# A change to a kernel

A Trainium2 kernel in raw Bass. Each change is traced through the code before it is run; then its result is given, and at the end why.

## The inputs

From the reference program:

~~~python
kernel_name = 'mk_xattn_ffn_d2_seqx_r8_3b5448'
~~~

The reference program's inputs, by name, type and shape:

~~~text
x: float32 [4, 256, 512]
ctx_4096: float32 [4, 1601, 512]
L0_xattn_Wq_d: float32 [512, 64]
L0_xattn_W_qk: float32 [64, 512]
L0_xattn_Wkv_d: float32 [512, 32]
L0_xattn_Wv_u: float32 [32, 512]
L0_ffn_weight_q: int32 [512, 512]
L0_ffn_scale: float32 [512, 4]
L0_ffn_zero_point: float32 [512, 4]
L0_ffn_bias: float32 [512]
L1_xattn_Wq: float32 [1536, 512]
L1_xattn_Wk: float32 [384, 512]
L1_xattn_Wv: float32 [384, 512]
L1_xattn_Wo: float32 [512, 1536]
L1_ffn_W: float32 [512, 512]
L1_ffn_b: float32 [512]
L1_ffn_A: float32 [512, 32]
L1_ffn_Bmat: float32 [32, 512]
L1_ffn_LiMEs: float32 [8, 32]
~~~

## The kernel

This version passes the check below. Parts that the changes do not touch are left out, as marked.

~~~python
from contextlib import ExitStack
import concourse.bass as bass
from concourse import mybir
F32 = mybir.dt.float32
F32R = mybir.dt.float32r
I32 = mybir.dt.int32
ALU = mybir.AluOpType
ACT = mybir.ActivationFunctionType
AX = mybir.AxisListType.X
ds = bass.ds
P = 128
BANK = 512
B, T, D = 4, 256, 512
NC = 1601
DC = D // P
TT = T // P
# ... lines 17 to 19 left out
H1, KV1, HD1 = 16, 4, 96
S1 = float(HD1) ** -0.5
G = 4
NG = H0 // G
GC = G * T
QT = GC // P
R, NE = 32, 8
WK = KV1 * HD1
WV = WK + HD0
L1 = T
NK = T + NC
# ... lines 31 to 37 left out
class Chain:
    def __init__(self, engine, sem, per, b=0):
        self.engine, self.sem, self.n = engine, sem, 0
        self.base = b * per + ONE if per else 0
    def mark(self, ins):
        self.n += 1
        ins.then_inc(self.sem, 1)
# ... lines 45 to 47 left out
def layernorm(dve, chain, out, x, st, mv, v, t, u, y, pause=lambda: None, between=lambda: None):
# ... lines 49 to 53 left out
    chain.mark(dve.tensor_scalar(v[:, 0:1], mv[:, 0, 1:2], EPS, None, ALU.add))
    chain.link(dve.bn_aggr(mv[:, 1, :], st[:, 1, :]))
    chain.link(dve.tensor_scalar(v[:, 1:2], mv[:, 1, 1:2], EPS, None, ALU.add))
    chain.link(dve.tensor_scalar(t[:, :].bitcast(I32), v[:, :].bitcast(I32), 1, None, ALU.logical_shift_right))
    chain.link(dve.tensor_scalar(y[:, :].bitcast(I32), t[:, :].bitcast(I32), -1.0, RSQRT_GUESS, ALU.mult, ALU.add))
    for _ in range(3):
        pause()
        chain.link(dve.tensor_tensor(t[:, :], y[:, :], y[:, :], ALU.mult))
        chain.link(dve.scalar_tensor_tensor(u[:, :], t[:, :], -0.5, v[:, :], ALU.mult, ALU.mult))
        chain.link(dve.scalar_tensor_tensor(y[:, :], u[:, :], 1.5, y[:, :], ALU.add, ALU.mult))
    last = None
    for i in range(TT):
        between()
        last = dve.tensor_scalar(out[:, i, :], x[:, i, :], mv[:, i, 0:1], y[:, i:i + 1], ALU.subtract, ALU.mult)
# ... lines 68 to 71 left out
def shift_rows(dve, rows, turned, negid):
    return dve.tensor_tensor(rows.rearrange("p (j m) -> p j m", j=QT),
                             turned.rearrange("p (o m) -> p o m", o=1).broadcast_to([QT, QT, P]),
                             negid[:, :].rearrange("p (j o) -> p j o", o=1).broadcast_to([QT, QT, P]), ALU.mult)
def build(nc, A, out):
    q_scr = nc.dram_tensor("q_scr", (B, 2, H1 * HD1, T), F32, kind="Internal").ap()
    k_scr = nc.dram_tensor("k_scr", (B, 2, KV1 * HD1, NK), F32, kind="Internal").ap()
    v_scr = nc.dram_tensor("v_scr", (B, 2, P, KT1, WK), F32, kind="Internal").ap()
# ... lines 80 to 86 stand in the diff
        ident = sb("ident", [P, P])
        negid = sb("negid", [QT, QT])
        ps = ctx.enter_context(nc.psum_tensor("ps", [P, 8 * BANK], F32))
        ln = {n: sb(f"ln_{n}", s) for n, s in
              (("st", [P, TT, 6]), ("mv", [P, TT, 2]), ("v", [P, TT]), ("t", [P, TT]), ("u", [P, TT]), ("y", [P, TT]))}
        w1T = sb("w1T", [P, DC, D])
        home = [sb(f"home{i}", [P, n], F32R) for i, n in enumerate((NK + 1, 2 * GC, NK + 1))]
        with ExitStack() as early:
            def weight(name, cols, dt=F32R):
                return early.enter_context(nc.sbuf_tensor(name, [P, DC, cols], dt))
            wkvh, wkvl = weight("wkvh", WV + WK), weight("wkvl", WV + WK)
            wqh, wql = weight("wqh", H1 * HD1), weight("wql", H1 * HD1)
            w0T = weight("w0T", D, F32)
            small = {n: early.enter_context(nc.sbuf_tensor(n, shape, F32)) for n, shape in
                     (("bias0", [P, D]), ("wqd", [P, DC, LQ]), ("wqk", [LQ, H0, 3 * HD0]), ("wvu", [P, NG * 2, 2, HD0 + 1]),
                      ("cq", [LQ, T]))}
            context_products(nc, A, ident, negid, ps, ln, home, wkvh, wkvl, wqh, wql, w0T, w1T, *small.values(),
# ... lines 104 to 110 stand in the diff
    TILES = [3, 3, 3, 4]
    NP = len(SIZES)
    N = B * NP
    KB = WK // P
    NW = 4
    F_Q, F_0, F_1, F_O, F_END = 6, 18, 22, 26, 42
    XW = SIZES[-1] + 1
    C0 = 3 * HD0
    with ExitStack() as ctx:
        def sb(name, shape, dt=F32):
            return ctx.enter_context(nc.sbuf_tensor(name, shape, dt))
        def sem(name):
            return ctx.enter_context(nc.semaphore(name))
        cnat = sb("cnat", [P, 3, 3, D])
        ctail = sb("ctail", [P, D])
        xa = sb("xa", [P, TT, D])
        xh, xl = [[home[i][:, 0:DC * XW].rearrange("p (c m) -> p c m", c=DC), sb(name, [P, DC, XW], F32R)]
                  for i, name in ((1, "xh"), (2, "xl"))]
        kst = [home[0][:, 0:4 * XW].rearrange("p (j r m) -> p j r m", j=2, r=2)[:, j] for j in range(2)] +             [sb("kst", [P, 2, XW], F32R)]
# ... lines 130 to 132 left out
        wrow = sb("wrow", [P, NW, D])
        wd = sb("wd", [P, DC, HD0])
        w0i = sb("w0i", [P, DC, D], I32)
        w0s = sb("w0s", [P, DC, D // P])
        w0z = sb("w0z", [P, DC, D // P])
# ... lines 138 to 158 left out
        def groups(n):
# ... lines 160 to 166 left out
            order = [("k", n, 0), ("c", n - 1), ("k", n, 1), ("k", n, 2)]
# ... lines 168 to 174 left out
        def last_reader(g):
            kind = g[0]
# ... lines 177 to 179 left out
        at, count = {}, {"act": 0, "dve": 0}
# ... lines 181 to 184 left out
        order = list(at)
# ... lines 186 to 189 left out
        def read(g):
            return done[last_reader(g)], at[g][1]
# ... lines 192 to 202 left out
        def _(sp):
            def load_w(w):
# ... lines 205 to 215 left out
                else:
                    r, kv = divmod(w - F_O, KV1)
# ... lines 218 to 232 left out
            def store_c(n):
                b, p = divmod(n, NP)
                sp.wait_ge(*read(("c", n)))
# ... lines 236 to 242 left out
            def load_small(n):
                if n == 1:
                    sp.dma_start(w0i[:, :, :], A["L0_ffn_weight_q"].rearrange("(a p) i -> p a i", p=P)).then_inc(w_0, 16)
                    sp.dma_start(w0s[:, :, :], A["L0_ffn_scale"].rearrange("(a p) i -> p a i", p=P)).then_inc(w_0, 16)
                    sp.dma_start(w0z[:, :, :], A["L0_ffn_zero_point"].rearrange("(a p) i -> p a i", p=P)).then_inc(w_0, 16)
                elif n == 2:
                    sp.dma_start(xa[:, :, :], A["x"][0].rearrange("(t p) d -> p t d", p=P)).then_inc(xa_in, 16)
                    sp.dma_start(wqd[:, :, :], A["L0_xattn_Wq_d"].rearrange("(c p) n -> p c n", p=P)).then_inc(w_small, 16)
                    sp.dma_start(bias0[:, :], A["L0_ffn_bias"].rearrange("(a n) -> a n", a=1).to_broadcast([P, D]))\
                        .then_inc(w_small, 16)
                elif n == 3:
                    for r in range(3):
                        sp.dma_start(wqk[:, :, r * HD0:(r + 1) * HD0],
                                     A["L0_xattn_W_qk"].rearrange("l (h e) -> l h e", e=HD0)).then_inc(w_small, 16)
# ... lines 257 to 267 left out
            for n in range(N):
# ... lines 269 to 272 left out
                for j in range(KB):
                    r0 = L1 + p * 3 * P
                    sp.wait_ge(*read(("k", n, j)))
                    sp.dma_start(k_scr[b, :, j * P:(j + 1) * P, r0:r0 + SIZES[p]].rearrange("r p m -> p r m"),
# ... lines 277 to 280 left out
                    load_w(w)
                for t in range(TILES[p]):
                    sp.wait_ge(*read(("v", n, t)))
                    for w in weights_of(n)[t:t + 1]:
                        if w >= F_O:
# ... lines 286 to 292 stand in the diff
                sp.dma_start(v_scr[b, :, :, k0:k0 + 3, :].rearrange("r p k e -> p r (k e)"),
                             vst[:, :, 0:3, :].bitcast(F32).rearrange("p r k e -> p r (k e)")).then_inc(v_st, 16)
                if TILES[p] == 4:
                    m = rows_in(n, 3)
                    sp.dma_start(v_scr[b, :, 0:m, KT1 - 1, :].rearrange("r p e -> p r e"), vst[0:m, :, 3, :].bitcast(F32))\
# ... lines 298 to 307 left out
        def _(pool):
            ready = Chain(pool, const, 0)
            ready.link(pool.memset(ident[:, :], 0.0))
            ready.link(pool.affine_select(out=ident[:, :], in_=ident[:, :], compare_op=ALU.not_equal, fill=1.0,
# ... lines 312 to 317 left out
            ready.link(pool.memset(negid[:, :], 0.0))
# ... lines 319 to 321 left out
        def _(pe):
            def open_bank(g):
                n = at[g][0]
                if n >= 4:
                    pe.wait_ge(*read(order[n - 4]))
                return bank_of(g)
            def turn(n):
# ... lines 329 to 331 left out
                pe.wait_ge(ctx_in[s], 16 * sum(1 + (TILES[m % NP] == 4) for m in range(s, n + 1, 3)))
# ... lines 333 to 351 left out
            def keys_of(n, j):
                out = open_bank(("k", n, j))
                if n == 0:
                    pe.wait_ge(*read(("w", j)))
# ... lines 356 to 366 left out
            def values_of(n, t):
                out = open_bank(("v", n, t))
                if n == 0 and t == 0:
                    pe.wait_ge(*read(("w", F_Q - 1)))
# ... lines 371 to 378 left out
            def turn_c(n):
                out = open_bank(("c", n))
                for t in range(TILES[n % NP]):
                    pe.wait_ge(*read(("v", n, t)))
# ... lines 383 to 394 left out
            def latent_queries():
                out = open_bank(("cq",))
                pe.wait_ge(*read(("x", 1)))
# ... lines 398 to 421 left out
        def _(act):
            act.dma_start(wd[:, :, :], A["L0_xattn_Wkv_d"].rearrange("(c p) n -> p c n", p=P)).then_inc(w_d, 16)
            def piece_hi(n):
# ... lines 425 to 427 left out
                for half in range(2):
                    act.wait_ge(tp, DC * n + 2 * half + 2)
                    src = ps[:, 2 * half * BANK:(2 * half + 2) * BANK].rearrange("p (c m) -> p c m", c=2)
                    act.copy(xh[n % 2][:, 2 * half:2 * half + 2, 0:k], src[:, :, 0:k]).then_inc(xh_done, 1)
            def weight(w):
                src = bank_of(("w", w)).rearrange("p (c m) -> p c m", c=DC)
                if w < F_0:
# ... lines 435 to 437 left out
                    act.copy(dst, src).then_inc(w_hi, 1)
                elif w < F_1:
                    act.wait_ge(*turned(("w", w)))
                    act.copy(w0T[:, :, (w - F_0) * P:(w - F_0 + 1) * P], src).then_inc(done["act"], 1)
                elif w >= F_O:
# ... lines 443 to 445 left out
                    act.copy(wo_out[:, w % 2, 0, :], bank_of(("w", w))[0:HD1, :]).then_inc(w_hi, 1)
            def keys_hi(n, j):
# ... lines 448 to 450 left out
                act.copy(kst[j][:, 0, 0:SIZES[n % NP]], bank_of(("k", n, j))[:, 0:SIZES[n % NP]]).then_inc(k_hi, 1)
            def values_hi(n, t):
# ... lines 453 to 456 left out
                act.copy(vst[0:m, 0, t, :], bank_of(("v", n, t))[0:m, HD0:WV]).then_inc(v_hi, 1)
            def c_copy(n):
# ... lines 459 to 461 left out
                act.copy(cs[:, 0:SIZES[n % NP]], bank_of(("c", n))[0:C0, 0:SIZES[n % NP]]).then_inc(c_hi, 1)
            for n in range(N + 1):
                for g in groups(n):
                    if g[0] == "w":
                        weight(g[1])
                        if g[1] == 0:
                            piece_hi(0)
                            act.wait_ge(w_d, 16)
                            act.copy(wkvh[:, :, WK:WK + HD0], wd[:, :, :]).then_inc(wd_hi, 1)
# ... lines 471 to 480 left out
                    elif g[0] == "cq":
                        act.wait_ge(*turned(g))
                        act.copy(cq[:, :], bank_of(g)[0:LQ, 0:T]).then_inc(done["act"], 1)
# ... lines 484 to 486 left out
        def _(dve):
# ... lines 488 to 502 left out
            def weight(w):
                src = bank_of(("w", w)).rearrange("p (c m) -> p c m", c=DC)
                if w < F_0:
# ... lines 506 to 510 left out
                    dve.tensor_tensor(lo, src, hi, ALU.subtract).then_inc(done["dve"], 1)
                elif F_1 <= w < F_O:
                    dve.wait_ge(*turned(("w", w)))
                    dve.tensor_copy(w1T[:, :, (w - F_1) * P:(w - F_1 + 1) * P], src).then_inc(done["dve"], 1)
                elif w >= F_O:
                    dve.wait_ge(w_hi, F_0 + w - F_O + 1)
                    dve.tensor_tensor(wo_out[:, w % 2, 1, :], bank_of(("w", w))[0:HD1, :], wo_out[:, w % 2, 0, :],
                                      ALU.subtract).then_inc(done["dve"], 1)
# ... lines 519 to 537 left out
            def group(n, g):
                if g[0] == "w":
                    weight(g[1])
                    if g[1] == 0:
                        piece_lo(0)
                        dve.wait_ge(wd_hi, 1)
                        dve.tensor_tensor(wkvl[:, :, WK:WK + HD0], wd[:, :, :], wkvh[:, :, WK:WK + HD0],
                                          ALU.subtract).then_inc(wd_lo, 1)
# ... lines 546 to 563 left out
def latent_attention_and_ffn(nc, A, ident, negid, ps, ln, home, wkvh, wkvl, wqh, wql, w0T, bias0, wqd, wqk, wvu, cq,
                             cst_scr, cv_scr, q_scr, k_scr, v_scr, x_scr):
    S = B * NG
# ... lines 567 to 571 left out
    NI = QT * len(cuts)
# ... lines 573 to 575 left out
    NQ, NKL = H1 * HD1 // T, -(-WK // T)
# ... lines 577 to 579 left out
    with ExitStack() as ctx:
        def sb(name, shape, dt=F32):
            return ctx.enter_context(nc.sbuf_tensor(name, shape, dt))
        def sem(name):
            return ctx.enter_context(nc.semaphore(name))
# ... lines 585 to 616 left out
        def maxima(s, first, end):
# ... lines 618 to 686 left out
        at, order, count = {}, [], {"act": 0, "dve": 0}
# ... lines 688 to 695 left out
        def read(g):
            return (row_done, g[1] + 1) if g[0] == "row" else (done[last_reader(g)], at[g][1])
# ... lines 698 to 702 left out
        def _(sp):
# ... lines 704 to 710 left out
            def load_rows(b, dst, sem):
                sp.dma_start(dst, A["x"][b].rearrange("(t p) d -> p t d", p=P)).then_inc(sem, 16)
            def store_x(e):
                sp.wait_ge(xn_done, 2 * e + 2)
                sp.dma_start(x_scr[e], x[:, e % 2, :, :].rearrange("p a d -> p (a d)")).then_inc(x1_st, 16)
            def store_qkv(e):
                for u in range(NU):
                    sp.wait_ge(*read(("q", e, u)))
# ... lines 719 to 729 left out
            def load_first_group():
                sp.wait_ge(s_mm, (B - 1) * NG * KT)
                for part, (dst, k) in enumerate(((home[0], k0_in), (home[2], k0_in))):
                    sp.dma_start(dst[0:HD1, 0:NK].bitcast(F32), k_scr[0, part, 0:HD1, :]).then_inc(k[part], 16)
                    sp.dma_start(home[1][0:HD1, part * GC:(part + 1) * GC].bitcast(F32).rearrange("d (g t) -> d g t", g=G),
                                 q_scr[0, part, 0:G * HD1, :].rearrange("(g d) t -> d g t", g=G)).then_inc(q0_in[part], 16)
# ... lines 736 to 770 left out
        def _(pe):
# ... lines 772 to 803 left out
            def latents(out, e, u):
                if u == 0:
                    pe.wait_ge(*read(("xt", e, 1, 1)))
                if u < NQ + NKL:
                    wh, wl, m0 = (wqh, wql, u * T) if u < NQ else (wkvh, wkvl, (u - NQ) * T)
# ... lines 809 to 822 left out
            def ring_item(g):
                n, out = at[g][0], bank_of(g)
                if n >= RB:
                    pe.wait_ge(*read(order[n - RB]))
                if g[0] == "max":
# ... lines 828 to 830 left out
                    if i == 0 and s < S:
                        pe.wait_ge(*read(("a", b, 2 * grp + 1)))
# ... lines 833 to 858 left out
                elif g[0] == "cq":
                    pe.wait_ge(*read(("xat", g[1], 1)))
                    for c in range(DC):
                        mm = pe.matmul(out[0:LQ, 0:T], wqd[:, c, :], xaT[:, c, :], start=(c == 0), stop=(c == DC - 1))
                elif g[0] == "a":
                    if g[1] and g[2] == 0:
                        pe.wait_ge(*read(("cq", g[1])))
# ... lines 866 to 871 left out
                elif g[0] == "ffn":
                    if g[2] == 0:
                        pe.wait_ge(*read(("xt", g[1], 0, 0)))
                        pe.wait_ge(*read(("xt", g[1], 0, 1)))
# ... lines 876 to 894 left out
        def _(act):
# ... lines 896 to 903 left out
            def copy_o(s):
# ... lines 905 to 907 left out
                act.copy(osb[:, :], bank(OB)).then_inc(o_done, 1)
            def ring_item(g):
# ... lines 910 to 913 left out
                if g[0] == "xat":
                    act.copy(xaT[:, 2 * g[2]:2 * g[2] + 2, :], src.rearrange("p (c m) -> p c m", c=2)).then_inc(done["act"], 1)
                elif g[0] == "cq":
                    act.copy(cq[:, :], src[0:LQ, 0:T]).then_inc(done["act"], 1)
                elif g[0] == "a":
                    act.copy(ast[0:HD1, g[2] * BANK:(g[2] + 1) * BANK], src[0:HD1, :]).then_inc(ahi, 1)
                elif g[0] == "xt":
                    dst = (xth if g[2] else xT)[:, 2 * g[3]:2 * g[3] + 2, :]
                    act.copy(dst, src.rearrange("p (c m) -> p c m", c=2)).then_inc(xth_done if g[2] else done["act"], 1)
                else:
# ... lines 924 to 926 left out
                    act.copy(qst[:, u % 2, 0, 0:width(u)].bitcast(F32R), src[:, 0:width(u)]).then_inc(qhi, 1)
# ... lines 928 to 941 left out
        def _(dve):
# ... lines 943 to 955 left out
            def attended(s, src):
# ... lines 957 to 968 left out
                dve.wait_ge(*read(("raise", s)))
                dve.wait_ge(step_f, chain.n)
                for t in range(TT):
                    xs = x[:, b % 2, t, g * P:(g + 1) * P].rearrange("p (h c e) -> p c h e", h=2, c=2)
# ... lines 973 to 975 left out
            def ring_item(g):
# ... lines 977 to 979 left out
                if g[0] == "max":
# ... lines 981 to 987 left out
                    if i == NI - 1:
                        dve.wait_ge(*read(g))
# ... lines 990 to 992 left out
                elif g[0] == "row":
# ... lines 994 to 997 left out
                    shift_rows(dve, rows, src[0:QT, 0:P], negid).then_inc(row_done, 1)
# ... lines 999 to 1006 left out
                elif g[0] == "a":
                    lo = ast[2 * HD0:3 * HD0, g[2] * BANK:(g[2] + 1) * BANK]
                    dve.wait_ge(ahi, 8 * g[1] + g[2] + 1)
                    dve.tensor_tensor(lo, src[2 * HD0:3 * HD0, :], lo, ALU.subtract).then_inc(done["dve"], 1)
                elif g[0] == "xt":
                    cols = slice(2 * g[3], 2 * g[3] + 2)
                    if g[2] == 0:
                        dve.wait_ge(*turned(g))
                        dve.tensor_copy(xT[:, cols, :], src.rearrange("p (c m) -> p c m", c=2)).then_inc(done["dve"], 1)
                    else:
                        dve.wait_ge(xth_done, 2 * g[1] + g[3] + 1)
                        dve.tensor_tensor(xtl[:, cols, :], src.rearrange("p (c m) -> p c m", c=2), xth[:, cols, :],
                                          ALU.subtract).then_inc(done["dve"], 1)
                elif g[0] == "ffn":
                    _, e, t = g
                    xs = x[:, e % 2, t, :]
                    dve.wait_ge(*turned(g))
                    dve.tensor_tensor(xs, src, xs, ALU.add).then_inc(done["dve"], 1)
                    dve.wait_ge(*read(g))
                    chain.link(dve.tensor_tensor(xs, xs, bias0[:, :], ALU.add))
                    if t == TT - 1:
                        normalise(e, 1)
                else:
                    _, e, u = g
                    n = width(u)
                    dve.wait_ge(qhi, NU * e + u + 1)
                    dve.tensor_tensor(qst[:, u % 2, 1, 0:n].bitcast(F32R), src[:, 0:n], qst[:, u % 2, 0, 0:n], ALU.subtract)\
# ... lines 1034 to 1046 stand in the diff
        def sem(name):
            return ctx.enter_context(nc.semaphore(name))
        kh = [home[0][0:HD1 + QT, :]] + [sb(f"kh{i}", [HD1 + QT, NK + 1], F32R) for i in (1, 2)]
        kl = [home[2][0:HD1, :], sb("kl1", [HD1, NK + 1], F32R)]
        vh = sb("vh", [P, 2, KT, HD1 + 1], F32R)
# ... lines 1052 to 1058 stand in the diff
        xT = sb("xT1", [P, DC, T])
        x = sb("x1", [P, B, TT, D])
        xn = sb("xn1", [P, TT, D])
        o = sb("o1", [P, GC])
        oh = sb("o1h", [HD1, GC], F32R)
        ol = sb("o1l", [HD1, GC], F32R)
        rec = sb("rec1", [P, G * TT])
        pm = sb("pm1", [P, QT, len(cuts)])
        mx = sb("mx1", [P, QT])
# ... lines 1068 to 1070 left out
        z = sb("z", [R, B, T])
        h8all = sb("h8all", [P, B, NE])
        dlall = sb("dlall", [P, B, NE])
        zp = sb("zp", [R + 1, B, T])
        li = sb("li", [NE, R])
        bm = sb("bm", [R + 1, D])
# ... lines 1077 to 1084 left out
        top = sb("top", [P, B, NE])
        wt = sb("wt", [P, B, NE])
        r4 = sb("r4", [P, B])
        wT = sb("wT", [NE, B * P])
        sums = sb("sums", [QT, P])
        w_small, const = sem("w_small1"), sem("const1")
# ... lines 1091 to 1097 stand in the diff
        av_mm, o_done, n_done = sem("values1"), sem("o_copied1"), sem("x_normal")
        oh_done, ol_done = sem("o_hi"), sem("o_lo")
        step, w_mix, mix_ones = sem("dve_step1"), sem("w_mixture"), sem("mixture_ones")
        to_exp, from_exp, to_pe, from_pe = sem("exp_asked"), sem("exp_given"), sem("pe_asked"), sem("pe_given")
        bm_done, zp_done, d_mm, y_done, o_st = sem("bm_scaled"), sem("zp_ready"), sem("delta_product"), sem("y_ready"), \
            sem("out_stored")
        block = ctx.enter_context(nc.Block())
        OB, M0, RB, SB = 3, 5, 3, 3
        def bank(i, n=BANK):
            return ps[:, i * BANK:i * BANK + n]
        def beside(s):
# ... lines 1109 to 1122 stand in the diff
        def delta_bank(n):
            return bank(4 + n % 4 if n < (B - 1) * TT else n % TT)
        ring = {}
        for s in range(S + 1):
            for item in beside(s) + (last_batch() if s == S else []):
                if item:
                    ring[item] = len(ring)
        def read(kind, a, i):
            return ring_done, ring[kind, a, i] + 1
        def loads(s, slots):
            return 16 * (s // slots + (s % slots > 0))
        @block.sync
        def _(sp):
            def load_k(s, part):
                b, kv = divmod(s, KV1)
                dst, sem = ((kh[s % 3], kh_in[s % 3]), (kl[s % 2], kl_in[s % 2]))[part]
                sp.dma_start(dst[0:HD1, 0:NK].bitcast(F32), k_scr[b, part, kv * HD1:(kv + 1) * HD1, :]).then_inc(sem, 16)
            def load_q(s, part):
                b, kv = divmod(s, KV1)
                dst, sem = ((qh[s % 3], qh_in[s % 3]), (ql[s % 2], ql_in[s % 2]))[part]
                src = q_scr[b, part, kv * G * HD1:(kv + 1) * G * HD1, :].rearrange("(g d) t -> d g t", g=G)
                sp.dma_start(dst[0:HD1, :].bitcast(F32).rearrange("d (g t) -> d g t", g=G), src).then_inc(sem, 16)
            def load_v(s, t0, t1, sem):
                b, kv = divmod(s, KV1)
                cols = slice(kv * HD1, (kv + 1) * HD1)
                for part, v in ((0, vh), (1, vl)):
                    sp.dma_start(v[:, s % 2, t0:t1, 0:HD1].bitcast(F32), v_scr[b, part, :, t0:t1, cols]).then_inc(sem, 16)
            def load_values(s):
                b, kv = divmod(s, KV1)
                load_v(s, FIRST if s == 0 else 0, KT - 1, v_in[s % 2])
                for part, v in ((0, vh), (1, vl)):
                    sp.dma_start(v[0:keys[-1], s % 2, KT - 1, 0:HD1].bitcast(F32),
# ... lines 1155 to 1162 stand in the diff
            load_values(0)
            load_k(1, 0)
            load_q(1, 0)
            load_wo(0)
            load_x(0)
            load_k(1, 1)
            load_q(1, 1)
# ... lines 1170 to 1177 stand in the diff
                sp.wait_ge(s_mm, (s + 1) * KT * 2)
                if s + 3 < S:
                    load_k(s + 3, 0)
                    load_q(s + 3, 0)
                if s + 2 < S:
                    load_k(s + 2, 1)
# ... lines 1184 to 1192 left out
        def _(pool):
# ... lines 1194 to 1199 left out
            for n in range(S * KT):
                m = keys[n % KT]
                for half in range(2):
                    cols = slice(half * BANK, (half + 1) * BANK)
                    pool.wait_ge(exp_done, 2 * n + half + 1)
                    pool.tensor_tensor(pl[0:m, n % 2, cols], pf[0:m, half, :], ph[0:m, n % 2, cols].bitcast(F32),
                                       ALU.subtract).then_inc(plo, 1)
        @block.tensor
        def _(pe):
            def ring_item(kind, a, i):
                n = ring[kind, a, i]
                at = bank(M0 + n % RB)
                if n >= RB:
                    pe.wait_ge(ring_done, n - RB + 1)
                if kind == "max":
# ... lines 1215 to 1219 left out
                    j, ch = i // len(cuts), i % len(cuts)
                    k0, _, k = cuts[ch]
                    mm = pe.matmul(at[:, 0:k], qh[a % 3][0:HD1, j * P:(j + 1) * P], kh[a % 3][0:HD1, k0:k0 + k],
                                   start=True, stop=True)
                elif kind == "sum":
                    pe.wait_ge(sum_in, (a + 1) * 16)
# ... lines 1226 to 1238 stand in the diff
                    for c in range(2):
                        for t in range(TT):
                            mm = pe.transpose(at[:, c * T + t * P:c * T + (t + 1) * P],
                                              xn[:, t, (2 * i + c) * P:(2 * i + c + 1) * P], ident[:, :])
                elif kind == "h":
                    if i == 0:
                        pe.wait_ge(*read("turn", a, 1))
                    for c in range(DC):
                        mm = pe.matmul(at, xT[:, c, i * P:(i + 1) * P], w1T[:, c, :], start=(c == 0), stop=(c == DC - 1))
                elif kind == "z":
                    if a == B - 1:
                        pe.wait_ge(*read("turn", a, 1))
                    for c in range(DC):
                        mm = pe.matmul(at[0:R, 0:T], aw[:, c, :], xT[:, c, :], start=(c == 0), stop=(c == DC - 1))
                elif kind == "h8":
                    for c in range(DC):
                        mm = pe.matmul(at[:, 0:NE], xT[:, c, 1:T:2], w1T[:, c, 0:NE], start=(c == 0), stop=(c == DC - 1))
                else:
                    pe.wait_ge(*read("z", a, 0))
                    mm = pe.matmul(at[:, 0:NE], z[:, a, 1:T:2], liT[:, :], start=True, stop=True)
                mm.then_inc(ring_mm, 1)
            def max_rows(s):
                pe.wait_ge(mxr_done, s)
                pe.transpose(bank(M0)[0:QT, 0:P], mx[:, :], ident[:, :]).then_inc(row_mm, 1)
            def scores(s, kt, fill):
# ... lines 1264 to 1269 left out
                for half in range(2):
# ... lines 1271 to 1273 left out
                    cols = slice(half * BANK, (half + 1) * BANK)
# ... lines 1275 to 1280 left out
            def values(s, kt, fill):
# ... lines 1282 to 1290 left out
                for half in range(2):
                    out, cols = bank(OB + half)[0:HD1 + 1, :], slice(half * BANK, (half + 1) * BANK)
                    pe.wait_ge(phi, 2 * n + half + 1)
                    pe.matmul(out, vh[0:m, s % 2, kt, :], ph[0:m, n % 2, cols], start=(kt == 0), stop=False)
                    pe.matmul(out, vl[0:m, s % 2, kt, :], ph[0:m, n % 2, cols], start=False, stop=False)
                    pe.wait_ge(plo, 2 * n + half + 1)
                    mm = pe.matmul(out, vh[0:m, s % 2, kt, :], pl[0:m, n % 2, cols], start=False, stop=(kt == KT - 1))
                    if half == 0:
                        fill()
                mm.then_inc(av_mm, 1)
            for s in range(S):
                if s == 1:
                    pe.wait_ge(w_small, 48)
                items = iter(beside(s))
                def fill():
                    item = next(items, None)
                    if item:
                        ring_item(*item)
                if s == 0:
                    scores(0, 0, lambda: None)
                for kt in range(KT):
                    if kt + 1 < KT:
                        scores(s, kt + 1, fill)
                        fill()
                    elif s + 1 < S:
                        scores(s + 1, 0, lambda: None)
                    if s + 1 < S and kt == KT - 2:
# ... lines 1318 to 1323 left out
            for item in beside(S) + last_batch():
                ring_item(*item)
            pe.wait_ge(exp_done, 2 * S * KT)
            pe.wait_ge(o_done, 2 * S)
            pe.wait_ge(mix_ones, 2)
            pe.wait_ge(to_pe, 1)
            pe.matmul(bank(2)[0:2, 0:P], pmx[:, :], ident[:, :], start=True, stop=True).then_inc(from_pe, 1)
            pe.wait_ge(to_pe, 2)
            pe.matmul(bank(3)[:, 0:2], ones2[:, :], dg[:, :], start=True, stop=True).then_inc(from_pe, 1)
            for t in range(TT):
                for c in range(DC):
                    pe.matmul(bank(t), xT[:, c, t * P:(t + 1) * P], w1T[:, c, :], start=(c == 0), stop=False)
# ... lines 1336 to 1352 left out
        def _(act):
            act.dma_start(aw[:, :, :], A["L1_ffn_A"].rearrange("(c p) r -> p c r", p=P)).then_inc(w_small, 16)
            with nc.allow_non_contiguous_dma(reason="256 values"):
                act.dma_start(liT[:, :], A["L1_ffn_LiMEs"].rearrange("e r -> r e")).then_inc(w_small, 16)
            act.dma_start(bias8[:, :], A["L1_ffn_b"][0:NE].rearrange("(a n) -> a n", a=1).to_broadcast([P, NE]))\
                .then_inc(w_small, 16)
            act.dma_start(bm[0:R, :], A["L1_ffn_Bmat"]).then_inc(w_mix, 16)
            act.dma_start(bm[R:R + 1, :], A["L1_ffn_b"].rearrange("(a n) -> a n", a=1)).then_inc(w_mix, 16)
            act.dma_start(li[:, :], A["L1_ffn_LiMEs"]).then_inc(w_mix, 16)
            def probs(s, kt):
# ... lines 1363 to 1365 left out
                for half in range(2):
                    src = bank((2 * n + half) % SB)[0:keys[kt], :]
                    cols = slice(half * BANK, (half + 1) * BANK)
                    act.wait_ge(s_mm, 2 * n + half + 1)
                    act.activation(ph[0:keys[kt], n % 2, cols], src, ACT.Exp, scale=S1).then_inc(phi, 1)
                    if 2 * n + half >= 2:
                        act.wait_ge(plo, 2 * n + half - 1)
                    act.activation(pf[0:keys[kt], half, :], src, ACT.Exp, scale=S1).then_inc(exp_done, 1)
# ... lines 1374 to 1395 stand in the diff
            act.activation(wt[:, :, :], lg[:, :, :], ACT.Exp, scale=-2.0).then_inc(from_exp, 1)
        @block.vector
        def _(dve):
            def max_all(s):
                dve.wait_ge(*read("max", s, NI - 1))
                if s > 1:
                    dve.wait_ge(row_mm, s - 1)
                dve.reduce_max(mx[:, :], pm[:, :, :], AX).then_inc(mxr_done, 1)
            def rows_of(s):
                dve.wait_ge(row_mm, s)
                shift_rows(dve, qh[s % 3][HD1:HD1 + QT, :], bank(M0)[0:QT, 0:P], negid).then_inc(row_done, 1)
            def ring_item(kind, a, i):
# ... lines 1408 to 1422 stand in the diff
                    j, ch = i // len(cuts), i % len(cuts)
                    ins = dve.reduce_max(pm[:, j, ch:ch + 1], at[:, 0:cuts[ch][1]], AX)
                elif kind == "sum":
                    ins = dve.reciprocal(rec[:, :], at[:, 0:QT])
# ... lines 1427 to 1432 stand in the diff
                    ins = dve.tensor_tensor(x[:, a, i, :], at, x[:, a, i, :], ALU.add)
                elif kind == "z":
                    ins = dve.tensor_copy(z[:, a, :], at[0:R, 0:T])
                elif kind == "h8":
                    ins = dve.tensor_tensor(h8all[:, a, :], at[:, 0:NE], bias8[:, :], ALU.add)
                else:
                    ins = dve.tensor_copy(dlall[:, a, :], at[:, 0:NE])
# ... lines 1440 to 1448 stand in the diff
            dve.wait_ge(w_small, 48)
            dve.wait_ge(w_mix, 48)
            dve.tensor_scalar(bm[0:R, :], bm[0:R, :], 16.0 / R, None, ALU.mult).then_inc(bm_done, 1)
            for s in range(S):
                items = iter(beside(s))
                def fill(n):
                    for _ in range(n):
                        item = next(items, None)
                        if item:
                            ring_item(*item)
                if s % KV1 == 1 and s > 1:
                    normalise((s - 1) // KV1 - 1, lambda: fill(1))
                for kt in range(KT):
                    late = kt > KT - 4
                    if kt + 1 < KT:
# ... lines 1464 to 1469 stand in the diff
            for item in beside(S):
                ring_item(*item)
            normalise(B - 1, lambda: None)
            for item in last_batch():
                ring_item(*item)
            link = chain.link
            flat = "p b e -> p (b e)"
            dve.wait_ge(ring_done, len(ring))
            for i, rows in enumerate((h8all, dlall)):
                sf = rows[:, :, :].rearrange(flat)
                link(dve.scalar_tensor_tensor(ab[:, i, :], sf, -1.0, sf, ALU.mult, ALU.max))
# ... lines 1481 to 1484 left out
            link(dve.reciprocal(sc[:, 2:3], sc[:, 1:2]))
            dve.tensor_scalar(dg[:, :], ident[0:2, 0:2], sc[:, 2:3], 0.5, ALU.mult, ALU.mult).then_inc(to_pe, 1)
            dve.wait_ge(from_pe, 2)
            link(dve.tensor_copy(scl[:, :], bank(3)[:, 0:2]))
            link(dve.tensor_scalar(pb[:, :, :], dlall[:, :, :], scl[:, 1:2], None, ALU.mult))
            link(dve.scalar_tensor_tensor(lg[:, :, :], h8all[:, :, :], scl[:, 0:1], pb[:, :, :], ALU.mult, ALU.add))
# ... lines 1491 to 1493 left out
            dve.tensor_tensor(lg[:, :, :], lg[:, :, :], over(r4[:, :]), ALU.subtract).then_inc(to_exp, 1)
# ... lines 1495 to 1509 left out
            dve.tensor_tensor(wt[:, :, :], wt[:, :, :], over(r4[:, :]), ALU.mult).then_inc(to_pe, 1)
# ... lines 1511 to 1513 left out
            for b in range(B):
                dve.tensor_tensor(zp[0:R, b, :].rearrange("r (a n) -> r a n", n=2),
                                  z[:, b, :].rearrange("r (a n) -> r a n", n=2),
                                  bank(3)[0:R, b * P:(b + 1) * P].rearrange("r (a o) -> r a o", o=1).broadcast_to([R, P, 2]),
                                  ALU.mult).then_inc(zp_done, 1)
            for n in range(B * TT):
                b, t = divmod(n, TT)
                dve.wait_ge(d_mm, n + 1)
                dve.tensor_tensor(x[:, b, t, :], delta_bank(n), x[:, b, t, :], ALU.add).then_inc(y_done, 1)
# ... lines 1523 to 1540 left out
~~~

## The check

Each version is built for the chip and then run in the instruction-level simulator with its race detector on. The run must end, and the outputs must be finite and agree with the reference within bounds. A version can fail by a data race, a semaphore race, a deadlock, NaN or inf, wrong values, a read of memory that it has not written, or a refusal by the build. The simulator fills memory that was never written with NaN and refuses most reads of bytes that still belong to an earlier tile. The race detector takes semaphore waits and drains, with what follows from them, as order. Queue order serves between TensorE's matmuls and transposes, except in the row-tile case below; on another engine it does not order a compute instruction's write after an earlier compute instruction's read, whatever the distance. It also counts as data races, when nothing orders them, two engines on one PSUM bank and 32-partition quadrant, reads included; two matmuls from different row tiles of one tiling mode into one bank and quadrant; and two Pool instructions in which different Q7 cores both read or both write the same 16 partitions, the cores being counted from each operand's start partition. A wait on an engine's compute instruction covers its earlier compute instructions. Most reads of SBUF or PSUM bytes last written under another tensor's name are refused, padding included.

## Change 1, to the kernel above

~~~diff
--- before.py
+++ after.py
@@ -80,7 +80,9 @@
     cst_scr = nc.dram_tensor("cst_scr", (B, HD1, NC), F32, kind="Internal").ap()
     cv_scr = nc.dram_tensor("cv_scr", (B, P, KT0, HD0), F32, kind="Internal").ap()
     x_scr = nc.dram_tensor("x_scr", (B, P, TT * D), F32, kind="Internal").ap()
-    wo_scr = nc.dram_tensor("wo_turned", (H1 // G, 2, HD1, G, D), F32, kind="Internal").ap()
+    wo_scr = nc.dram_tensor("wo_turned", (H1 // G, 2, G, HD1, D), F32, kind="Internal").ap()
+    sum_scr = nc.dram_tensor("sum_scr", (1, GC), F32, kind="Internal").ap()
+    o_scr = nc.dram_tensor("o_scr", (G, HD1, T), F32, kind="Internal").ap()
     with ExitStack() as ctx:
         def sb(name, shape, dt=F32):
             return ctx.enter_context(nc.sbuf_tensor(name, shape, dt))
@@ -104,7 +106,7 @@
                              k_scr, v_scr, cst_scr, cv_scr, wo_scr)
             latent_attention_and_ffn(nc, A, ident, negid, ps, ln, home, wkvh, wkvl, wqh, wql, w0T, *small.values(),
                                      cst_scr, cv_scr, q_scr, k_scr, v_scr, x_scr)
-        grouped_attention(nc, A, ident, negid, ps, ln, home, q_scr, k_scr, v_scr, x_scr, wo_scr, w1T, out)
+        grouped_attention(nc, A, ident, negid, ps, ln, home, q_scr, k_scr, v_scr, x_scr, wo_scr, sum_scr, o_scr, w1T, out)
 def context_products(nc, A, ident, negid, ps, ln, home, wkvh, wkvl, wqh, wql, w0T, w1T, bias0, wqd, wqk, wvu, cq,
                      k_scr, v_scr, cst_scr, cv_scr, wo_scr):
     SIZES = [3 * P, 3 * P, 3 * P, NC - 9 * P]
@@ -286,7 +288,7 @@
                             r, kv = divmod(w - F_O, KV1)
                             sp.wait_ge(*read(("w", w)))
                             for part in range(2):
-                                sp.dma_start(wo_scr[kv, part, :, :, r * P:(r + 1) * P],
+                                sp.dma_start(wo_scr[kv, part, :, :, r * P:(r + 1) * P].rearrange("h d m -> d h m"),
                                              wo_out[:, w % 2, part, :].bitcast(F32).rearrange("d (h m) -> d h m", h=G))\
                                     .then_inc(o_st[w % 2], 16)
                 k0 = L1 // P + 3 * p
@@ -1034,13 +1036,16 @@
                         .then_inc(done["dve"], 1)
             for g in to_read:
                 ring_item(g)
-def grouped_attention(nc, A, ident, negid, ps, ln, home, q_scr, k_scr, v_scr, x_scr, wo_scr, w1T, out):
+def grouped_attention(nc, A, ident, negid, ps, ln, home, q_scr, k_scr, v_scr, x_scr, wo_scr, sum_scr, o_scr, w1T, out):
     S = B * KV1
     KT = KT1
     keys = [P] * (KT - 1) + [NK - (KT - 1) * P]
     cuts = widths(NK, 4)
     NI = QT * len(cuts)
     FIRST = 4
+    OC = G * HD1 // P
+    OW = D // 2
+    NO = TT * D // OW
     with ExitStack() as ctx:
         def sb(name, shape, dt=F32):
             return ctx.enter_context(nc.sbuf_tensor(name, shape, dt))
@@ -1052,7 +1057,13 @@
         vl = sb("vl", [P, 2, KT, HD1 + 1], F32R)
         qh = [home[1][0:HD1 + QT, 0:GC]] + [sb(f"qh{i}", [HD1 + QT, GC], F32R) for i in (1, 2)]
         ql = [home[1][0:HD1, GC:2 * GC], sb("ql1", [HD1, GC], F32R)]
-        woT = sb("woT", [HD1, 2, G, D], F32R)
+        woT = sb("woT", [P, 2, OC, D], F32R)
+        woL = sb("wo_last", [HD1, 2, G, D], F32R)
+        recs = sb("sums_inverted", [QT, P])
+        orec = sb("o1_inverted", [HD1, GC])
+        os = sb("o1s", [P, OC, T])
+        osh = sb("o1sh", [P, OC, T], F32R)
+        osl = sb("o1sl", [P, OC, T], F32R)
         ph = sb("ph", [P, 2, GC], F32R)
         pl = sb("pl", [P, 2, GC], F32R)
         pf = sb("pf", [P, 2, BANK])
@@ -1091,7 +1102,10 @@
         kh_in, qh_in = [[sem(f"{n}_in{i}") for i in range(3)] for n in ("kh", "qh")]
         kl_in, ql_in, v_in = [[sem(f"{n}_in{i}") for i in range(2)] for n in ("kl", "ql", "v")]
         v0_in, x_in, ones = sem("v0_in"), sem("x1_in"), sem("key_ones")
-        wo_in, sum_in = sem("wo_in"), sem("sum_in")
+        wo_in, wol_in, sum_in = sem("wo_in"), sem("wo_last_in"), sem("sum_in")
+        rec_done, rec_out, rec_in = sem("sums_inverted"), sem("inverted_sent"), sem("inverted_spread")
+        o_out, os_in = sem("o_sent"), sem("o_stacked")
+        on_done, osh_done, osl_done = sem("o_normal"), sem("o_stacked_hi"), sem("o_stacked_lo")
         ring_mm, ring_done, mxr_done = sem("ring_product"), sem("ring_read"), sem("max_ready1")
         row_mm, row_done = sem("max_turned1"), sem("max_row1")
         s_mm, phi, exp_done, plo = sem("scores1"), sem("probs_hi"), sem("probs1"), sem("probs_lo")
@@ -1109,14 +1123,17 @@
             maxima = [("max", s + 1, i) for i in range(NI)] if s + 1 < S else []
             if s == 0:
                 return [None] * 12 + maxima
+            if s == S:
+                return [("sum", s - 1, 0)] + [("out", s - 1, i) for i in range(TT * G)]
             e = (s - 1) // KV1 - 1 if s % KV1 == 1 else -1
-            later = [[], [], [], [("turn", e, 0), ("turn", e, 1)], [], [("h", e, 0)], [("h", e, 1)], [("z", e, 0), ("h8", e, 0)]] \
-                if e >= 0 else [[]] * (TT * G)
-            order, maxima = (maxima[:12] if s < S - 1 else [None] * 12 * (s < S)) + [("sum", s - 1, 0)], maxima[12:]
-            for i in range(TT * G):
-                order += maxima[:2] + [("out", s - 1, i)] + later[i]
-                maxima = maxima[2:]
-            return order + maxima + ([("dl", e, 0)] if e >= 0 else [])
+            later = [("turn", e, 0), ("turn", e, 1), ("h", e, 0), ("h", e, 1), ("z", e, 0), ("h8", e, 0), ("dl", e, 0)] \
+                if e >= 0 else [None] * 7
+            most = maxima or [None] * NI
+            order = most[:14] + later[:2] + most[14:19] + later[2:3] + most[19:23] + later[3:4] + most[23:26] + later[4:6] + \
+                most[26:28] + later[6:] + [None] * 5
+            for i in range(NO):
+                order += [("stacked", s - 1, i), most[28 + i]]
+            return order
         def last_batch():
             e = B - 1
             return [("turn", e, 0), ("turn", e, 1), ("z", e, 0), ("h8", e, 0), ("dl", e, 0)]
@@ -1155,8 +1172,11 @@
                                  v_scr[b, part, 0:keys[-1], KT - 1, kv * HD1:(kv + 1) * HD1]).then_inc(v_in[s % 2], 16)
             def load_wo(s):
                 if s:
-                    sp.wait_ge(ring_mm, ring["out", s - 1, TT * G - 1] + 1)
-                sp.dma_start(woT[:, :, :, :].bitcast(F32), wo_scr[s % KV1].rearrange("r d h m -> d r h m")).then_inc(wo_in, 16)
+                    sp.wait_ge(ring_mm, ring["stacked", s - 1, NO - 1] + 1)
+                for part in range(2):
+                    sp.dma_start(woT[:, part, :, :].bitcast(F32),
+                                 wo_scr[s % KV1, part].rearrange("h d m -> (h d) m").rearrange("(c p) m -> p c m", p=P))\
+                        .then_inc(wo_in, 16)
             def load_x(b):
                 sp.dma_start(x[:, b, :, :].rearrange("p a d -> p (a d)"), x_scr[b]).then_inc(x_in, 16)
             load_v(0, 0, FIRST, v0_in)
@@ -1170,8 +1190,11 @@
             load_values(1)
             load_k(2, 0)
             load_q(2, 0)
+            for part in range(2):
+                sp.dma_start(woL[:, part, :, :].bitcast(F32), wo_scr[KV1 - 1, part].rearrange("h d m -> d h m"))\
+                    .then_inc(wol_in, 16)
             for s in range(S):
-                if 0 < s:
+                if 0 < s < S - 1:
                     load_wo(s)
                 if s % KV1 == 2 and s // KV1 + 1 < B:
                     load_x(s // KV1 + 1)
@@ -1226,13 +1249,25 @@
                     mm = pe.matmul(at[:, 0:QT], sums[:, :], ident[0:QT, 0:QT], start=True, stop=True)
                 elif kind == "out":
                     if i == 0:
-                        pe.wait_ge(wo_in, 16 * (a + 1))
-                        pe.wait_ge(ol_done, a + 1)
+                        pe.wait_ge(wol_in, 32)
+                        pe.wait_ge(ol_done, 1)
                     h, t = i // TT, i % TT
                     cols = slice(h * T + t * P, h * T + (t + 1) * P)
-                    pe.matmul(at, oh[:, cols], woT[:, 0, h, :], start=True, stop=False)
-                    pe.matmul(at, oh[:, cols], woT[:, 1, h, :], start=False, stop=False)
-                    mm = pe.matmul(at, ol[:, cols], woT[:, 0, h, :], start=False, stop=True)
+                    pe.matmul(at, oh[:, cols], woL[:, 0, h, :], start=True, stop=False)
+                    pe.matmul(at, oh[:, cols], woL[:, 1, h, :], start=False, stop=False)
+                    mm = pe.matmul(at, ol[:, cols], woL[:, 0, h, :], start=False, stop=True)
+                elif kind == "stacked":
+                    if i == 0:
+                        pe.wait_ge(wo_in, 32 * (a + 1))
+                        pe.wait_ge(osh_done, a + 1)
+                        pe.wait_ge(osl_done, a + 1)
+                    t, m0 = i // (D // OW), i % (D // OW) * OW
+                    n_mm = 0
+                    for left, part in ((osh, 0), (osh, 1), (osl, 0)):
+                        for c in range(OC):
+                            mm = pe.matmul(at[:, 0:OW], left[:, c, t * P:(t + 1) * P], woT[:, part, c, m0:m0 + OW],
+                                           start=(n_mm == 0), stop=(n_mm == 3 * OC - 1))
+                            n_mm += 1
                 elif kind == "turn":
                     if i == 0:
                         pe.wait_ge(n_done, a + 1)
@@ -1374,22 +1409,43 @@
             def send_sums(s):
                 act.wait_ge(o_done, 2 * s + 2)
                 act.dma_start(sums[:, :], o[HD1:HD1 + 1, :].rearrange("o (j m) -> o j m", j=QT)).then_inc(sum_in, 16)
-                act.copy(oh[:, :], o[0:HD1, :]).then_inc(oh_done, 1)
+            def send_parts(s):
+                act.wait_ge(rec_done, s + 1)
+                act.dma_start(sum_scr[0].rearrange("(j m) -> j m", j=QT), recs[:, :]).then_inc(rec_out, 16)
+            def spread_parts(s):
+                act.wait_ge(rec_out, 16 * (s + 1))
+                act.dma_start(orec[:, :], sum_scr.to_broadcast([HD1, GC])).then_inc(rec_in, 16)
+            def send_o(s):
+                act.wait_ge(on_done, s + 1)
+                act.dma_start(o_scr.rearrange("g d t -> d g t"), o[0:HD1, :].rearrange("d (g t) -> d g t", g=G))\
+                    .then_inc(o_out, 16)
+            def stack_o(s):
+                act.wait_ge(o_out, 16 * (s + 1))
+                act.dma_start(os[:, :, :], o_scr.rearrange("g d t -> (g d) t").rearrange("(c p) t -> p c t", p=P))\
+                    .then_inc(os_in, 16)
+            def stacked_hi(s):
+                act.wait_ge(os_in, 16 * (s + 1))
+                if s:
+                    act.wait_ge(ring_mm, ring["stacked", s - 1, NO - 1] + 1)
+                act.copy(osh[:, :, :], os[:, :, :]).then_inc(osh_done, 1)
             probs(0, 0)
             for s in range(S):
                 for kt in range(KT):
                     if kt:
                         probs(s, kt)
-                    if kt == 1 and s:
-                        send_sums(s - 1)
+                    if s:
+                        step = {2: send_parts, 3: spread_parts, 6: send_o, 7: stack_o, 9: stacked_hi}.get(kt)
+                        if step:
+                            step(s - 1)
                 if s + 1 < S:
                     probs(s + 1, 0)
                 act.wait_ge(av_mm, (s + 1) * KT)
                 if s:
-                    act.wait_ge(ring_mm, ring["out", s - 1, TT * G - 1] + 1)
+                    act.wait_ge(o_out, 16 * s)
                 for half in range(2):
                     act.copy(o[0:HD1 + 1, half * BANK:(half + 1) * BANK], bank(OB + half)[0:HD1 + 1, :]).then_inc(o_done, 1)
-            send_sums(S - 1)
+                send_sums(s)
+            act.copy(oh[:, :], o[0:HD1, :]).then_inc(oh_done, 1)
             act.wait_ge(to_exp, 1)
             act.activation(pb[:, :, :], lg[:, :, :], ACT.Exp).then_inc(from_exp, 1)
             act.wait_ge(to_exp, 2)
@@ -1408,15 +1464,16 @@
                 n = ring[kind, a, i]
                 at = bank(M0 + n % RB)
                 if kind == "sum":
-                    dve.wait_ge(oh_done, a + 1)
+                    dve.wait_ge(oh_done, 1)
                     dve.tensor_tensor(ol[:, :], o[0:HD1, :], oh[:, :].bitcast(F32), ALU.subtract).then_inc(ol_done, 1)
                 if kind == "max" and i == 0 and a > 1:
                     dve.wait_ge(mxr_done, a - 1)
-                if kind == "sum" and a:
-                    dve.wait_ge(*read("out", a - 1, TT * G - 1))
                 if kind == "out":
                     dve.wait_ge(*(read("out", a, i - TT) if i >= TT else read("sum", a, 0)))
-                    if i == 0:
+                if kind == "stacked":
+                    if a % KV1:
+                        dve.wait_ge(*read("stacked", a - 1, i))
+                    elif i == 0:
                         dve.wait_ge(x_in, 16 * (a // KV1 + 1))
                 dve.wait_ge(ring_mm, n + 1)
                 if kind == "max":
@@ -1427,6 +1484,9 @@
                 elif kind == "out":
                     xs = x[:, a // KV1, i % TT, :]
                     ins = dve.scalar_tensor_tensor(xs, at, rec[:, i:i + 1], xs, ALU.mult, ALU.add)
+                elif kind == "stacked":
+                    xs = x[:, a // KV1, i // (D // OW), i % (D // OW) * OW:(i % (D // OW) + 1) * OW]
+                    ins = dve.tensor_tensor(xs, at[:, 0:OW], xs, ALU.add)
                 elif kind == "turn":
                     ins = dve.tensor_copy(xT[:, 2 * i:2 * i + 2, :], at.rearrange("p (c m) -> p c m", c=2))
                 elif kind == "h":
@@ -1440,9 +1500,18 @@
                 ins.then_inc(ring_done, 1)
             chain = Chain(dve, step, 0)
             def normalise(e, pause):
-                dve.wait_ge(*read("out", KV1 * e + KV1 - 1, TT * G - 1))
+                dve.wait_ge(*(read("stacked", KV1 * e + KV1 - 1, NO - 1) if e < B - 1 else read("out", S - 1, TT * G - 1)))
                 layernorm(dve, chain, xn, x[:, e, :, :], ln["st"], ln["mv"], ln["v"], ln["t"], ln["u"],
                           ln["y"], pause, pause).then_inc(n_done, 1)
+            def invert(s):
+                dve.wait_ge(sum_in, 16 * (s + 1))
+                dve.reciprocal(recs[:, :], sums[:, :]).then_inc(rec_done, 1)
+            def normal_o(s):
+                dve.wait_ge(rec_in, 16 * (s + 1))
+                dve.tensor_tensor(o[0:HD1, :], o[0:HD1, :], orec[:, :], ALU.mult).then_inc(on_done, 1)
+            def stacked_lo(s):
+                dve.wait_ge(osh_done, s + 1)
+                dve.tensor_tensor(osl[:, :, :], os[:, :, :], osh[:, :, :].bitcast(F32), ALU.subtract).then_inc(osl_done, 1)
             for i in (1, 2):
                 dve.memset(kh[i][HD1:HD1 + QT, :].bitcast(F32), 1.0).then_inc(ones, 1)
                 dve.memset(kh[i][0:HD1, NK:NK + 1].bitcast(F32), 0.0).then_inc(ones, 1)
@@ -1464,6 +1533,12 @@
                         fill(2)
                     if not late:
                         fill(2)
+                    if s and kt == 0:
+                        invert(s - 1)
+                    if s and kt == 4:
+                        normal_o(s - 1)
+                    if s and kt == 8:
+                        stacked_lo(s - 1)
                     if s + 1 < S and kt == KT - 3:
                         max_all(s + 1)
                         rows_of(s + 1)
~~~

### Trace

1. Hunks in diff order.
 - DRAM: `wo_scr` becomes (4, 2, 4, 96, 512). `sum_scr` (1, 1024) and `o_scr` (4, 96, 256) are new.
 - The `grouped_attention` call and signature gain the two scratches. The store to `wo_scr` goes through "h d m -> d h m".
 - Constants: OC = 4*96/128 = 3, OW = 256, NO = 2*512/256 = 4.
 - SBUF: `woT` is reshaped to [128,2,3,512]. `woL`, `recs`, `orec`, `os`, `osh`, `osl` are new.
 - Semaphores: nine new ones.
 - `beside`: "sum" and "out" remain only at s == S; "stacked" items are added and the order is rebuilt.
 - sync: `load_wo` uses two DMAs and waits on "stacked"; `woL` is loaded once.
 - PE: "out" uses `woL`; "stacked" is a nine-matmul group into `at[:, 0:256]`.
 - ACT: six helpers are run at kt 2, 3, 6, 7 and 9; `send_sums(s)` moves to the end of each s; `oh` is copied once.
 - DVE: "stacked" adds into x; `normalise` has a new wait; `invert`, `normal_o` and `stacked_lo` run after the fills of kt 0, 4 and 8.

2. Space. `woT` goes from 16384 to 12288 bytes. Added are 16384 (`woL`), 512 (`recs`), 4096 (`orec`) and 3*3072. Net growth is 26112 bytes per partition. The printed tensors sum to about 204000 bytes (home 23056, w1T 8192, kh/kl 22296, vh/vl 23280, qh/ql 12288, x 16384, and so on), against about 212992 usable. Small tensors on left-out lines add to that, but the margin exceeds 5 KiB.

3. Weights layout. `wo_scr[kv, part]` flattened "(h d) m" has 384 rows in three blocks of 128, and `o_scr` "(g d) t" flattens the same way, so contraction rows agree. `woT` for a = 0..14 comes from `load_wo(0)` and `if 0 < s < S - 1`. The 32 per load match `pe.wait_ge(wo_in, 32 * (a + 1))`. Slice 15 uses `woL` = `wo_scr[3]`, and 15 % 4 = 3. Consistent.

4. Is `o` overwritten too early? The ACT copy in slice s waits `act.wait_ge(o_out, 16 * s)`, which follows `on_done` and hence DVE's in-place multiply. The DMA read of row 96 completes before `sum_in`, on which `invert` waits; ACT then waits `rec_done`. Ordered.

5. Is `os` rewritten while DVE still reads it? `stack_o(s)` comes after `send_o(s)`, whose `act.wait_ge(on_done, s + 1)` is met by DVE's `normal_o(s)`, later on DVE than `stacked_lo(s-1)`; a wait on an engine's compute instruction covers its earlier compute instructions. `osh` is rewritten only after `ring["stacked", s - 1, NO - 1] + 1`. `osl` is rewritten after DVE itself waited for those products through `ring_mm`. No open pair here.

6. `orec`, `sum_scr` and `o_scr` reuse: `rec_in` is waited on by DVE before `on_done`, which ACT waits on before the next slice; `os_in` is waited on by ACT in `stacked_hi`. Each scratch is written, waited for, then read within one slice.

7. Ring order for 0 < s < S. Lengths: 14 + 2 + 5 + 1 + 4 + 1 + 3 + 2 + 2 + 1 + 5 = 40. So indices 0..39 hold 28 maxima, seven later slots and five None, and index 40 is `("stacked", s - 1, 0)`. The remaining stacked items sit at 42, 44 and 46, for 48 entries in all.

8. DVE pops at an ordinary slice, s = 1. Each kt from 0 to 11 runs `fill(2)` twice, four pops, None included. After kt 8 that is 9*4 = 36 pops, indices 0..35, and then `stacked_lo(0)` runs. Index 40 is popped at kt 10, after it. `stacked_lo` waits `osh_done` from ACT at kt 9, which needs scores of kt 9; all ring items up to 35 have been read, so PE is not held by the ring there. Slices 1 to 4 are in order.

9. Does the same hold where `normalise` runs? The condition is `if s % KV1 == 1 and s > 1`, first at s = 5. It runs after `items = iter(beside(s))` and passes `lambda: fill(1)`, which `normalise` hands to `layernorm` as both `pause` and `between`. The printed lines call `pause()` three times in `for _ in range(3)` and `between()` TT = 2 times in the output loop. That is at least five pops before kt 0; left-out lines 49 to 53 could only add more.

10. Count at s = 5: 5 pops, then 36 by the end of the fills of kt 8, making 41. Indices 0..40 have been popped before `if s and kt == 8: stacked_lo(s - 1)` is reached. Index 40 is `("stacked", 4, 0)`.

11. Follow that item. On DVE, a = 4 has a % 4 == 0 and i == 0, so it waits `x_in`, then `dve.wait_ge(ring_mm, n + 1)`. The increment is PE's `mm.then_inc(ring_mm, 1)` for the same item. PE first runs `pe.wait_ge(osl_done, a + 1)`, that is osl_done >= 5.

12. Who raises `osl_done`? Only `stacked_lo`, once per call, on DVE. Calls for s = 1..4 bring it to 4. The fifth is `stacked_lo(4)`, behind the DVE wait of step 11 on the same in-order stream. DVE therefore waits for PE's item 40 and PE waits for DVE's `osl_done`. No other engine increments either semaphore in a way that frees them: `ring_mm` is raised only by PE's ring items, in ring order.

13. Could the five None entries give enough slack? They sit at 35..39 and are popped like any entry, since `next(items, None)` consumes them. Five early pops consume exactly that slack plus one: 41 against 40. The slack is short by one at the fewest possible pauses, so left-out extra pauses make it worse. An earlier stall at `invert` or `normal_o` in this slice does not matter, for it would be a hang as well.

14. Remaining places. "stacked" writes 256 columns in one bank from M0 = 5, over all 128 partitions, with one start flag: legal. `os` in `osl` is SBUF on both inputs, starting at partition 0. "out" at s == S waits `wol_in` 32 and `ol_done` 1, and DVE writes `ol` in "sum", popped earlier than "out". In ACT, local `step` hides the outer semaphore name; the printed ACT lines do not use that semaphore.

15. Weighing. No unordered access was found in slices 0 to 4, which run first. At s = 5 the wait cycle between `ring_mm` and `osl_done` follows from in-order streams on every schedule, and would recur at s = 9 and 13. The forecast is that the run stops in a deadlock.

Verdict before the run: it deadlocks (chance of passing: 5 in 100).

### Result

The version deadlocked.

~~~text
DeadlockException: Deadlock detected!
simulate(): machine quiescent with 63 timeline(s) still parked — deadlock:
  core 0 I-11097: parked on SemWait { wait: SyncWait { sync_type: semaphore, id: 195, ant_name: Some("ring_product"), wait_mode: sem_ge_imm, wait_value: Some(218), wait_reg: None }, receive_overhead_ns: 0 }
  core 0 I-11592: parked on SemWait { wait: SyncWait { sync_type: semaphore, id: 202, ant_name: Some("probs1"), wait_mode: sem_ge_imm, wait_value: Some(174), wait_reg: None }, receive_overhead_ns: 35 }
[cut]
~~~

## Trying a fix

Steps 9 to 13 found this. "probs1" 174 is Pool's wait for slice 5, kt 11, half 1, whose scores PE never issues. "ring_product" 218 is `load_wo(5)` on sync, wanting `("stacked", 4, 3)`, item 217; the cycle sits at item 211, `("stacked", 4, 0)`. The repair ties `stacked_lo` to that item.

~~~diff
--- before.py
+++ after.py
@@ -1472,4 +1472,6 @@
                     dve.wait_ge(*(read("out", a, i - TT) if i >= TT else read("sum", a, 0)))
                 if kind == "stacked":
+                    if i == 0:
+                        stacked_lo(a)
                     if a % KV1:
                         dve.wait_ge(*read("stacked", a - 1, i))
@@ -1538,6 +1540,4 @@
                     if s and kt == 4:
                         normal_o(s - 1)
-                    if s and kt == 8:
-                        stacked_lo(s - 1)
                     if s + 1 < S and kt == KT - 3:
                         max_all(s + 1)
~~~

DVE now writes `osl` just before it waits for the first product that reads it, however many items `normalise` pops. Its wait on `osh_done` needs ACT's kt 9, whose scores PE issues before index 40. Each of the fifteen calls still happens once, and `stacked_lo(s-1)` still precedes `normal_o(s)`, so `os` stays guarded. No space is added. The remaining risk is a fault after slice 5, in the last slices or in the values, which the deadlock hid. Chance of passing: 84 in 100.

The patched version passed the check.

The run confirms that the cycle is gone, and no fault after slice 5 showed; the patched version was not run on a chip. The two message lines shown are waits downstream of the cycle; the printed code places the cycle itself at item 211. The patch cures the fault: `stacked_lo(a)` precedes the `ring_mm` wait of its item at any pop count. In ordinary slices the split now comes at kt 10 instead of kt 8. `invert` and `normal_o` stay at fixed kt, a place to recount if `pause` pops more. That PE issues the kt 9 scores before index 40 rests partly on left-out lines.

## Why change 1 failed

The deciding rule comes from the code: each engine's waits run in program order, so a call that supplies a wait must not stand behind the item that needs it. Before the change the split into `ol` stood inside the "sum" item, ahead of its own `ring_mm` wait, so no number of pops could pass it. The Trainium skill's PSUM page gives VectorE a strict FIFO and matmuls program order, so a chip would hang too (not run).

The trace in hindsight. The forecast of a deadlock was right, and steps 9 to 12 decided it. Step 13 has one false phrase: five pops "consume exactly that slack plus one", said of five None entries. Index 35 is already popped in an ordinary slice by kt 8, so the usable slack is four (36 to 39), and five pops exceed it by one; its 41 against 40 stands. Step 1 miscounts the ACT helpers: five, not six, run at kt 2, 3, 6, 7 and 9 (`send_parts`, `spread_parts`, `send_o`, `stack_o`, `stacked_hi`); nothing later rests on that count. The space margin of step 2 rested partly on left-out tensors; the run reaching the simulator settles that everything fits, not the size of the margin. Step 9 gave a lower bound because part of `layernorm` is left out, and more pops would not change the cycle. The pass of the patched version bears out step 15's reading that this cycle was the fault.

To carry over. When a change places an engine's own step at a fixed loop position beside a shared item list, count the list pops on every path, including callbacks such as `pause`, and check that no item needing that step can be popped before it.
